# A change to a kernel

A Trainium2 kernel in raw Bass for eight cores. Each change is traced through the code before it is run; then its result is given, and at the end why.

## The inputs

From the reference program:

~~~python
kernel_name = 'mk_seq_preln_d1_jaxref_2048_43f538'
~~~

The reference program's inputs, by name, type and shape, before any split over the cores:

~~~text
L0_attn_x: float32 [4, 2048, 2048]
L0_attn_w_dq: float32 [2048, 768]
L0_attn_g_q: float32 [768]
L0_attn_w_uq: float32 [768, 3072]
L0_attn_w_dkv: float32 [2048, 512]
L0_attn_w_kr: float32 [2048, 64]
L0_attn_g_kv: float32 [512]
L0_attn_w_uk: float32 [512, 2048]
L0_attn_w_uv: float32 [512, 2048]
L0_attn_w_o: float32 [2048, 2048]
L0_ffn_wq_gate: int32 [5632, 2048]
L0_ffn_s_gate: float32 [5632]
L0_ffn_wq_up: int32 [5632, 2048]
L0_ffn_s_up: float32 [5632]
L0_ffn_wq_down: int32 [2048, 5632]
L0_ffn_s_down: float32 [2048]
~~~

## The kernel

This version passes the check below. Parts that the changes do not touch are left out, as marked.

~~~python
import math
import numpy as np
import ml_dtypes
import concourse.bass as bass
import concourse.mybir as mybir
from concourse.bass_utils import run_bass_kernel_spmd
F32 = mybir.dt.float32
BF16 = mybir.dt.bfloat16
I32 = mybir.dt.int32
AF = mybir.ActivationFunctionType
ALU = mybir.AluOpType
AX = mybir.AxisListType
S = 2048
DM = 2048
H = 16
NOPE = 128
RD = 64
VD = 128
QL = 768
KVL = 512
HID = 5632
NQ = 1024
NT = 16
SCALE = float(1.0 / math.sqrt(192.0))
LN_EPS = 1e-5
RMS_EPS = 1e-6
MAGIC = 8388608.0
NH = HID // 128
TOP = 229344
BASE = TOP - 201 * 1024
STG = 3
RING = 6
AHEAD = 4
UNITS = 24
NU = H * UNITS
KRING = 3
LOOK = 2
VP = VD + 2
ROOT_BITS = float(0x1FBD1DF5)
C_HI = 6.28125
C_MID = float(np.float32(2 * np.pi - C_HI))
C_LO = float(np.float64(2 * np.pi) - np.float64(C_HI) - np.float64(np.float32(C_MID)))
INV2PI = float(1.0 / (2 * np.pi))
LOG1E4_32 = float(np.log(10000.0) / 32.0)
class Count:
    def __init__(self, nc, name, table):
        self.guard = nc.semaphore(name)
        self.h = self.guard.__enter__()
        self.name, self.table, self.n = name, table, 0
    def up(self, *key, by=1):
        self.n += by
        self.table[(self.name,) + key] = self.n
        return self.h, by
    def dma(self, *key):
        return self.up(*key, by=16)
    def also(self, *key):
        self.table[(self.name,) + key] = self.n
    def at(self, *key):
        return self.h, self.table.get((self.name,) + key, 1)
    def now(self):
        return self.h, self.n
class Alloc:
    def __init__(self, nc):
        self.nc = nc
        self.guards = {}
        self.order = {}
        self.k = 0
    def put(self, name, g):
        t = g.__enter__()
        self.guards[name] = g
        self.order[name] = self.k
        self.k += 1
        return t
    def sb(self, name, shape, dt, side=None):
        return self.put(name, self.nc.sbuf_tensor("%s__%d" % (name, self.k), shape, dt, side=side))
    def ps(self, name, shape, dt=F32):
        return self.put(name, self.nc.psum_tensor("%s__%d" % (name, self.k), shape, dt))
    def free(self, *names):
        for name in sorted(names, key=lambda n: -self.order[n]):
            self.guards.pop(name).__exit__(None, None, None)
            self.order.pop(name)
class Mem:
    pass
def dram(nc):
    d = Mem()
    def inp(name, shape, dt=F32):
        return nc.dram_tensor(name, shape, dt, kind="ExternalInput").ap()
    d.x_own = inp("x_own", [NQ, DM])
    d.x_oth = inp("x_oth", [NQ, DM])
    d.pos = inp("pos", [128, NT])
# ... lines 91 to 106 left out
    d.y_out = nc.dram_tensor("y", [NQ, DM], F32, kind="ExternalOutput").ap()
    d.x1_scr = nc.dram_tensor("x1_scr", [NQ, DM], F32, kind="Internal").ap()
# ... lines 109 to 113 left out
    def at(name, shape, dt, kb):
        return nc.alloc_sbuf_tensor_at(name, shape, dt, offset=BASE + int((kb if kb < 64 else kb + 1) * 1024))
# ... lines 116 to 118 left out
    m.mask = sb("mask", [128, 64], BF16)
# ... lines 120 to 123 left out
    m.pos = sb("pos", [128, NT], F32)
    m.second = sb("second", [128, 1], F32)
    m.invf = sb("invf", [128, 32], F32)
    m.invfr = sb("invfr", [128, 32], F32)
    m.st = [sb("st%d" % i, [128, 32], F32) for i in range(3)]
# ... lines 129 to 138 left out
    m.ta, m.tk, m.t1, m.t2 = [at("trig%d" % i, [128, NT, 32], F32, 32 + 2 * i) for i in range(4)]
# ... lines 140 to 142 left out
    m.mdif = at("mdif", [128, 64], F32, 46.5)
# ... lines 144 to 148 left out
    m.cos = at("cos", [128, NT, 32], F32, 96)
    m.sin = at("sin", [128, NT, 32], F32, 98)
# ... lines 151 to 154 left out
    m.hT = [at("hT%d" % i, [128, 16, 128], BF16, 172 + 4 * i) for i in range(2)]
# ... lines 156 to 214 left out
        def c(name):
            self.every.append(Count(nc, name, table))
            return self.every[-1]
        self.pe, self.dve, self.act, self.pool = c("pe_done"), c("dve_done"), c("act_done"), c("pool_done")
        self.pos_in, self.gkv_in, self.small = c("pos_in"), c("gkv_in"), c("small_in")
        self.x_in = [c("x_in%d" % i) for i in range(6)]
        self.xr_in = [c("xr_in%d" % i) for i in range(2)]
        self.wkvr_in = [c("wkvr_in%d" % i) for i in range(4)]
# ... lines 223 to 233 left out
    def leave(self):
        for c in reversed(self.every):
            c.guard.__exit__(None, None, None)
def x_slot(n):
    return n % 4 if n < 8 else 4 + n % 2
def kv_bank(m, n):
    return m.ps_v[0] if n < 8 and n % 2 else m.ps_kv
def turned_count(s, n):
    return s.act if n < 8 else s.dve
def head_of(u):
    return u // UNITS
def slot_of(u):
    return 0 if u % UNITS < 8 else 1
def block_of(u):
    return u % UNITS if u % UNITS < 8 else u % UNITS - 8
def first_of(u):
    return u % UNITS in (0, 8)
def last_of(u):
    return u % UNITS in (7, UNITS - 1)
def pass_of(u):
    return 2 * head_of(u) + slot_of(u)
def is_masked(u):
    return slot_of(u) == 0 or block_of(u) >= 8
def start_of(u):
    return 64 * (block_of(u) % 8) if is_masked(u) else 0
def key_step(u):
    h, r = head_of(u), u % UNITS
    return (h + LOOK, {5: 0, 7: 1, 21: 2, 23: 3}[r]) if h < H - LOOK and r in (5, 7, 21, 23) else None
def norm_step(u):
    h, r = head_of(u), u % UNITS
    if r in (9, 11) and h < H - LOOK:
        return h + LOOK, (r - 9) // 2
    return (h - 1 + LOOK, 2 + r // 2) if r in (1, 3) and 1 <= h <= H - LOOK else None
def ctx_done(u):
    r = u % UNITS
    return 4 * head_of(u) + (3, 7, 19, 23).index(r) if r in (3, 7, 19, 23) else None
def ctx_turn(u):
    return ctx_done(u - 2) if u >= 2 else None
def ctx_bank(m, k):
    return m.ps_x[k // 2 % 2][k % 2]
def ctx_rows(m, k):
    return ctx_bank(m, k)[:, 0:2 * (VD + 1)].rearrange("p (c f) -> p c f", c=2)
def ctx_columns(m, k):
    return ctx_bank(m, k)[:, 260:388].bitcast(BF16)
def sync_program(e, d, m, s):
    def rows(n):
        src = d.x_oth if n < 8 else d.x_own
        e.dma_start(out=m.x[x_slot(n)][:, :], in_=src[(n % 8) * 128:(n % 8 + 1) * 128, :]).then_inc(*s.x_in[x_slot(n)].dma(n))
    rows(0)
    e.dma_start(out=m.pos[:, :], in_=d.pos).then_inc(*s.pos_in.dma("positions"))
    rows(1)
    e.dma_start(out=m.gkv[:, :], in_=d.g_kv_b).then_inc(*s.gkv_in.dma("g kv"))
    for n in range(2, NT):
        if 4 <= n < 8:
            e.wait_ge(*s.act.at("h", n - 4))
        elif n >= 10:
            e.wait_ge(*s.act.at("h", n - 2))
        rows(n)
        if n == 5:
            for out_t, in_t in ((m.second[:, :], d.second), (m.gq[:, :], d.g_q_b),
                                (m.sgate_c[:, :], d.s_gate_t), (m.sup_c[:, :], d.s_up_t)):
                e.dma_start(out=out_t, in_=in_t).then_inc(*s.small.dma("constants"))
    for h in range(H):
        e.wait_ge(*s.dve.at("bound", h))
        e.dma_start(out=m.qpe[64:65, h, :], in_=m.bnd[h:h + 1, :]).then_inc(*s.bound_in.dma(h))
    sync_second(e, d, m, s)
def gpsimd_program(e, d, m, s):
    pool = s.pool
    e.iota(m.invfr[:, :], [[1, 32]], base=0, channel_multiplier=0,
           allow_small_or_imprecise_dtypes=True).then_inc(*pool.up("iota freq"))
    e.iota(m.idif[:, :], [[-1, 128]], base=0, channel_multiplier=1,
           allow_small_or_imprecise_dtypes=True).then_inc(*pool.up("iota identity"))
    e.iota(m.mdif[:, :], [[1, 64]], base=0, channel_multiplier=-1,
           allow_small_or_imprecise_dtypes=True).then_inc(*pool.up("iota mask"))
    for i in range(4):
        e.dma_start(out=m.wkvr[:, 4 * i:4 * i + 4, :], in_=d.w_kvr[:, 4 * i:4 * i + 4, :]).then_inc(*s.wkvr_in[i].dma("kvr"))
    e.wait_ge(*s.pe.at("kv", 0))
    for i in range(4):
        e.dma_start(out=m.wcq[:, 4 * i:4 * i + 4, :], in_=d.w_cq[:, 4 * i:4 * i + 4, :]).then_inc(*s.wcq_in[i].dma("cq"))
    e.wait_ge(*s.pe.at("kv", 5))
    e.dma_start(out=m.wuv[:, :, :], in_=d.w_uv).then_inc(*s.wuv_in.dma("uv"))
    e.wait_ge(*s.pe.at("projected", NT - 1))
    e.dma_start(out=m.wq[0][:, :, :], in_=d.w_uq_pe).then_inc(*s.wq_in[0].dma("pe"))
    e.dma_start(out=m.wq[1][:, :, :], in_=d.w_uq_no[0, :, :, :]).then_inc(*s.wq_in[1].dma("no", 0))
# ... lines 318 to 322 left out
    for t in range(8):
# ... lines 324 to 328 left out
        e.tensor_tensor(m.qr[b][:, :, 0, :], qa[:, :, 0, :], qb[:, :, 1, :], ALU.subtract).then_inc(*pool.up("q lower", t))
        e.tensor_tensor(m.qr[b][:, :, 1, :], qa[:, :, 1, :], qb[:, :, 0, :], ALU.add).then_inc(*pool.up("q rotated", t))
    e.wait_ge(*s.pe.at("q pe", 7))
    for g in range(2):
        e.dma_start(out=m.wuk[g][:, :, :], in_=d.w_uk[g, :, :, :]).then_inc(*s.wuk_in[g].dma(g))
    for i in range(NU):
        if is_masked(i):
# ... lines 336 to 340 left out
            e.wait_ge(*s.act.at("exp", i))
            e.tensor_tensor(m.p[i % 4][:, a0:a0 + 64], m.p[i % 4][:, a0:a0 + 64], m.mask[:, :], ALU.mult).then_inc(*pool.up("masked", i))
        h = head_of(i)
        if i % UNITS == 10:
# ... lines 345 to 355 left out
def tensor_program(t, d, m, s):
    pe = s.pe
    def turn(n):
        t.wait_ge(*s.act.at("h", n))
        if n == 0:
            t.wait_ge(*s.dve.at("identity"))
        else:
            t.wait_ge(*s.dve.at("hT", n - 1))
            t.wait_ge(*s.act.at("hT", n - 1))
        for c in range(16):
            i = t.transpose(m.ps_h[:, c, :], m.h[n % 2][:, c * 128:(c + 1) * 128], m.iden[:, :])
            if c in (7, 15):
                i.then_inc(*pe.up("turned", n, c // 8))
    def project_kv(n):
        t.wait_ge(*s.dve.at("hT", n))
        t.wait_ge(*s.act.at("hT", n))
        if n >= 2:
            t.wait_ge(*s.dve.at("kv", n - 2 if n < 9 else n - 1))
        for c in range(16):
            if n == 0 and c % 4 == 0:
                t.wait_ge(*s.wkvr_in[c // 4].at("kvr"))
            i = t.matmul(kv_bank(m, n)[:, :], m.hT[n % 2][:, c, :], m.wkvr[:, c, 0:KVL], start=(c == 0), stop=(c == 15))
        i.then_inc(*pe.up("kv", n))
    def project_rest(n):
        hT = m.hT[n % 2]
        if n:
            t.wait_ge(*s.dve.at("k rotated", n - 1))
        if n >= 8:
            if n > 8:
                t.wait_ge(*s.dve.at("cq", n - 1))
            for c in range(16):
                if n == 8 and c % 4 == 0:
                    t.wait_ge(*s.wcq_in[c // 4].at("cq"))
                t.matmul(m.ps_cq[:, 0:512], hT[:, c, :], m.wcq[:, c, 0:512], start=(c == 0), stop=(c == 15))
                t.matmul(m.ps_cq[:, 512:QL], hT[:, c, :], m.wcq[:, c, 512:QL], start=(c == 0), stop=(c == 15))
        for c in range(16):
            i = t.matmul(m.ps_cq[:, QL:QL + RD], hT[:, c, :], m.wkvr[:, c, KVL:KVL + RD], start=(c == 0), stop=(c == 15))
        i.then_inc(*pe.up("projected", n))
    def turn_kv(n):
        t.wait_ge(*s.dve.at("kv", n))
        t.wait_ge(*s.dve.at("k rotated", n))
        if n > 8:
            t.wait_ge(*s.dve.at("cqT", n - 1))
        elif n:
            t.wait_ge(*s.act.at("kvT", n - 1))
        for c in range(4):
            t.transpose(m.ps_t[:, c, :], m.kvn[n % 2][:, c * 128:(c + 1) * 128], m.iden[:, :])
        t.transpose(m.ps_t[0:64, 4, :], m.kvn[n % 2][:, KVL:KVL + RD], m.iden[:, :]).then_inc(*pe.up("kv turned", n))
    def turn_cq(n):
        t.wait_ge(*s.dve.at("cq", n))
        t.wait_ge(*s.dve.at("kvT", n))
        for c in range(6):
            i = t.transpose(m.ps_t[:, c, :], m.cqn[n % 2][:, c * 128:(c + 1) * 128], m.iden[:, :])
        i.then_inc(*pe.up("cq turned", n))
    def values(pair, part):
        t.wait_ge(*s.dve.at("kvT", 8 + pair))
        if pair == 0:
            t.wait_ge(*s.wuv_in.at("uv"))
        kc = 2 * pair + part
        for hg in range(4):
            n = kc * 4 + hg
            if n >= 2:
                t.wait_ge(*(s.act if n % 2 else s.dve).at("v", n - 2))
            for c in range(4):
                i = t.matmul(m.ps_v[n % 2][:, :], m.kvT[:, c, kc * 128:(kc + 1) * 128], m.wuv[:, c, hg * 512:(hg + 1) * 512],
                             start=(c == 0), stop=(c == 3))
            i.then_inc(*pe.up("v", n))
    turn(0)
    for n in range(8):
        turn(n + 1)
        project_kv(n)
        project_rest(n)
        if n:
            turn_kv(n - 1)
    for n in range(8, NT):
        if n + 1 < NT:
            turn(n + 1)
        turn_kv(n - 1)
        project_kv(n)
        if n >= 10:
            values(n - 10, 0)
        project_rest(n)
        if n > 8:
            turn_cq(n - 1)
# ... lines 440 to 447 left out
    def rotated_part(n):
        if n:
            t.wait_ge(*s.dve.at("q products", n - 1))
        else:
            t.wait_ge(*s.wq_in[0].at("pe"))
            t.wait_ge(*s.dve.at("cqT", NT - 1))
            t.wait_ge(*s.act.at("v", 63))
        qp = m.ps_qp[:, :, :].rearrange("p g f -> p (g f)")
# ... lines 456 to 460 left out
    def turn_queries(n):
        t.wait_ge(*s.pool.at("q rotated", n))
        if n:
            t.wait_ge(*s.act.at("q pe", n - 1))
        else:
            t.wait_ge(*s.dve.at("k pe max", 1))
        rows = m.qr[n % 2][:, :, :, :].rearrange("p h two f -> p h (two f)")
        for h in range(H):
            i = t.transpose(m.ps_qt[:, h, :], rows[:, h, :], m.iden[:, :])
        i.then_inc(*pe.up("q turned", n))
# ... lines 471 to 491 left out
    def query_norms(h):
        for n in range(2):
            t.wait_ge(*s.act.at("q squares", h, n))
            if h == 0:
                t.wait_ge(*s.dve.at("k pe max", 0))
            elif h == 8:
                t.wait_ge(*s.act.at("q length", 0))
            t.matmul(m.ps_nq[:, n * 512:(n + 1) * 512], m.pick[:, 15 - h:143 - h], m.qsq[n][:, :],
                     start=(h % 8 == 0), stop=(h % 8 == 7)).then_inc(*pe.up("q norms", h, n))
    def rotated_norms():
        t.wait_ge(*s.dve.at("q pe sums", 7))
        for n in range(8):
            t.matmul(m.ps_nq[0:16, n * 128:(n + 1) * 128], m.qs[:, n, :], m.iden[:, :], start=False, stop=False)
    def rotated_key_norms():
        t.wait_ge(*s.act.at("k pe squares"))
        after = m.ps_qt[0:16, :, :].rearrange("p h f -> p (h f)").bitcast(F32)
        for n in range(4):
            out = (m.ps_nq[0:16, :] if n < 2 else after)[:, n % 2 * 512:(n % 2 + 1) * 512]
            t.matmul(out, m.ones_16[:, :], m.kpe_sq[:, n * 512:(n + 1) * 512], start=True, stop=True).then_inc(*pe.up("k pe norms", n))
# ... lines 511 to 519 left out
    def project_keys(h, n, out):
        g = h // 4
        if h % 4 == 0 and n == 0:
            t.wait_ge(*s.wuk_in[g % 2].at(g))
        for c in range(4):
            i = t.matmul(out, m.wuk[g % 2][:, c, (h % 4) * 128:(h % 4 + 1) * 128], m.kvT[:, c, n * 512:(n + 1) * 512],
                         start=(c == 0), stop=(c == 3))
        i.then_inc(*pe.up("k", h, n))
    def key_norms(h, n, out):
        t.wait_ge(*s.dve.at("k squares", h, n))
        t.matmul(out, m.pick[:, 15 - h:143 - h], m.ksq[:, n * 512:(n + 1) * 512], start=True, stop=True).then_inc(*pe.up("k norms", h, n))
    def first_norms(j):
        if j:
            t.wait_ge(*s.dve.at("k max", (j - 1) // 4, (j - 1) % 4))
        key_norms(j // 4, j % 4, m.ps_k[1][:, :])
# ... lines 535 to 550 left out
    def turn_context(k):
        t.wait_ge(*s.dve.at("ctx rows", k))
        for c in range(2):
            i = t.transpose(ctx_columns(m, k)[:, c * 128:(c + 1) * 128], m.cn[k % 2][:, c, :], m.iden[:, :])
        i.then_inc(*pe.up("ctx turned", k))
# ... lines 556 to 601 left out
def vector_program(v, d, m, s):
    dve = s.dve
    def after():
        v.wait_ge(*dve.now())
    v.memset(m.ones_16[:, :], 1.0).then_inc(*dve.up("ones"))
    v.memset(m.pick[:, :], 0.0).then_inc(*dve.up("zeros"))
    v.memset(m.epsln[:, :], LN_EPS).then_inc(*dve.up("eps"))
    v.memset(m.epsrms[:, :], RMS_EPS).then_inc(*dve.up("eps"))
    v.memset(m.kpe[64:65, :], 1.0).then_inc(*dve.up("ones row"))
    after()
    v.memset(m.pick[:, 15:16], 1.0).then_inc(*dve.up("pick"))
    v.wait_ge(*s.pool.at("iota mask"))
    v.tensor_scalar(m.iden[:, :], m.idif[:, :], 0.0, None, ALU.is_equal).then_inc(*dve.up("identity"))
    v.wait_ge(*s.act.at("freq"))
    v.wait_ge(*s.pos_in.at("positions"))
    for n in range(NT):
        v.tensor_scalar(m.ta[:, n, :], m.invf[:, :], m.pos[:, n:n + 1], None, ALU.mult).then_inc(*dve.up("angle"))
    after()
    v.tensor_scalar(m.tk[:, :, :], m.ta[:, :, :], INV2PI, None, ALU.mult).then_inc(*dve.up("turns"))
    after()
    v.tensor_scalar(m.tk[:, :, :], m.tk[:, :, :], MAGIC, None, ALU.add).then_inc(*dve.up("turns up"))
    after()
    v.tensor_scalar(m.tk[:, :, :], m.tk[:, :, :], -MAGIC, None, ALU.add).then_inc(*dve.up("turns whole"))
    for part in (C_HI, C_MID, C_LO):
        after()
        v.tensor_scalar(m.t1[:, :, :], m.tk[:, :, :], part, None, ALU.mult).then_inc(*dve.up("part"))
        after()
        v.tensor_sub(m.ta[:, :, :], m.ta[:, :, :], m.t1[:, :, :]).then_inc(*dve.up("reduced"))
    v.wait_ge(*s.act.at("sine"))
    v.tensor_mul(m.t1[:, :, :], m.tk[:, :, :], m.tk[:, :, :]).then_inc(*dve.up("sine squared"))
    def stats(n):
        st = m.st[n % 3]
        v.wait_ge(*s.x_in[x_slot(n)].at(n))
        if n >= 3:
            v.wait_ge(*s.act.at("h", n - 3))
        for j in range(4):
            v.bn_stats(st[:, 6 * j:6 * j + 6], m.x[x_slot(n)][:, j * 512:(j + 1) * 512]).then_inc(*dve.up("stats", n, j))
        after()
        v.bn_aggr(st[:, 24:26], st[:, 0:24]).then_inc(*dve.up("var", n))
        v.wait_ge(*s.act.at("dev", n))
        v.reciprocal(st[:, 27:28], st[:, 26:27]).then_inc(*dve.up("rdev", n))
        after()
        v.tensor_scalar(st[:, 28:29], st[:, 24:25], st[:, 27:28], -1.0, ALU.mult, ALU.mult).then_inc(*dve.up("shift", n))
    def turned_left(n):
        v.wait_ge(*s.pe.at("turned", n, 0))
        if n >= 2:
            v.wait_ge(*s.pe.at("projected", n - 2))
        v.tensor_copy(m.hT[n % 2][:, 0:8, :], m.ps_h[:, 0:8, :]).then_inc(*dve.up("hT", n))
    def kv_rows(n):
        rs = m.rs[n % 2]
        v.wait_ge(*s.act.at("kv dev", n))
        v.reciprocal(rs[:, 4:5], rs[:, 2:3]).then_inc(*dve.up("kv rdev", n))
        after()
        if n >= 2:
            v.wait_ge(*s.pe.at("kv turned", n - 2))
        v.scalar_tensor_tensor(m.kvn[n % 2][:, 0:KVL], kv_bank(m, n)[:, :], rs[:, 4:5], m.gkv[:, :],
                               ALU.mult, ALU.mult).then_inc(*dve.up("kv", n))
    def rotate_key(n):
        v.wait_ge(*(s.act.at("cq dev", n) if n >= 8 else s.pe.at("projected", n)))
        kr = m.ps_cq[:, QL:QL + RD].rearrange("p (two f) -> p two f", two=2)
        v.tensor_tensor(m.ra[:, 0:2, :], kr, m.cos[:, n, :].unsqueeze(1).to_broadcast([128, 2, 32]), ALU.mult).then_inc(*dve.up("k cos", n))
        v.tensor_tensor(m.ra[:, 2:4, :], kr, m.sin[:, n, :].unsqueeze(1).to_broadcast([128, 2, 32]), ALU.mult).then_inc(*dve.up("k sin", n))
        after()
        v.tensor_sub(m.kvn[n % 2][:, KVL:KVL + 32], m.ra[:, 0, :], m.ra[:, 3, :]).then_inc(*dve.up("k lower", n))
        v.tensor_add(m.kvn[n % 2][:, KVL + 32:KVL + 64], m.ra[:, 1, :], m.ra[:, 2, :]).then_inc(*dve.up("k rotated", n))
    def cq_rows(n):
        rs = m.rs[n % 2]
        v.reciprocal(rs[:, 5:6], rs[:, 3:4]).then_inc(*dve.up("cq rdev", n))
        after()
        if n >= 10:
            v.wait_ge(*s.pe.at("cq turned", n - 2))
        v.scalar_tensor_tensor(m.cqn[n % 2][:, :], m.ps_cq[:, 0:QL], rs[:, 5:6], m.gq[:, :],
                               ALU.mult, ALU.mult).then_inc(*dve.up("cq", n))
    def cq_columns(n):
        v.wait_ge(*s.pe.at("cq turned", n))
        v.tensor_copy(m.cqT[:, :, (n - 8) * 128:(n - 7) * 128], m.ps_t[:, 0:6, :]).then_inc(*dve.up("cqT", n))
    def value_rows(n):
        kc, hg = n // 4, n % 4
        v.wait_ge(*s.pe.at("v", n))
        v.tensor_copy(m.v[:, hg * 4:(hg + 1) * 4, kc, 0:VD], m.ps_v[0][:, :].rearrange("p (h f) -> p h f", h=4)).then_inc(*dve.up("v", n))
    stats(0)
    turned_left(0)
    stats(1)
    v.wait_ge(*s.gkv_in.at("g kv"))
    v.wait_ge(*s.act.at("trig"))
    v.tensor_mul(m.tk[:, :, :], m.tk[:, :, :], m.t2[:, :, :]).then_inc(*dve.up("half sine"))
    after()
    v.tensor_scalar(m.tk[:, :, :], m.tk[:, :, :], 2.0, None, ALU.mult).then_inc(*dve.up("sine 2"))
    v.tensor_scalar(m.t2[:, :, :], m.t1[:, :, :], -2.0, 1.0, ALU.mult, ALU.add).then_inc(*dve.up("cosine 2"))
    after()
    v.tensor_mul(m.t1[:, :, :], m.tk[:, :, :], m.t2[:, :, :]).then_inc(*dve.up("half sine 4"))
    after()
    v.tensor_mul(m.t2[:, :, :], m.tk[:, :, :], m.tk[:, :, :]).then_inc(*dve.up("sine 2 squared"))
    after()
    v.tensor_scalar(m.sin[:, :, :], m.t1[:, :, :], 2.0, None, ALU.mult).then_inc(*dve.up("sin"))
    v.tensor_scalar(m.cos[:, :, :], m.t2[:, :, :], -2.0, 1.0, ALU.mult, ALU.add).then_inc(*dve.up("cos"))
    for n in range(8):
        turned_left(n + 1)
        stats(n + 2)
        kv_rows(n)
        rotate_key(n)
        if n == 0:
            v.tensor_scalar(m.mask[0:64, :], m.mdif[0:64, :], 0.0, None, ALU.is_ge).then_inc(*dve.up("mask own"))
        if n == 7:
            v.wait_ge(*s.small.at("constants"))
            v.tensor_scalar(m.mask[64:128, :], m.mdif[64:128, :], 0.0, m.second[64:128, 0:1], ALU.mult, ALU.add).then_inc(*dve.up("mask"))
    for n in range(8, NT):
        if n + 1 < NT:
            turned_left(n + 1)
        if n > 8:
            kv_columns(v.tensor_copy, v, m, s, dve, n - 1)
        if n + 2 < NT:
            stats(n + 2)
        j = (n - 10) * 8
        if n >= 10:
            value_rows(j)
        kv_rows(n)
        if n >= 10:
            value_rows(j + 2)
        if n > 8:
            cq_columns(n - 1)
        if n >= 10:
            value_rows(j + 4)
        rotate_key(n)
        if n >= 10:
            value_rows(j + 6)
        cq_rows(n)
    kv_columns(v.tensor_copy, v, m, s, dve, NT - 1)
    for j in range(48, 56, 2):
        value_rows(j)
    cq_columns(NT - 1)
    for j in range(56, 64, 2):
        value_rows(j)
    def query_sums(n):
        v.wait_ge(*s.act.at("q pe squares", n))
        v.reduce_sum(m.qsf[:, n % 2, :], m.qrs[n % 2][:, :, :], AX.X).then_inc(*dve.up("q pe sums of", n))
        after()
        v.tensor_copy(m.qs[:, n, :], m.qsf[:, n % 2, :]).then_inc(*dve.up("q pe sums", n))
    def query_rows(h):
        v.wait_ge(*s.pe.at("q", 2 * h))
        v.tensor_copy(m.q[:, h, 0:512], m.ps_q[0 if h < 8 else (2 * h) % 4][:, :]).then_inc(*dve.up("q", 2 * h))
    def rotated_key_max():
        for i in range(2):
            ps = m.ps_qt[0:16, :, :].rearrange("p h f -> p (h f)").bitcast(F32) if i else m.ps_nq[0:16, :]
            v.wait_ge(*s.pe.at("k pe norms", 2 * i + 1))
            v.reduce_max(m.kmx[:, 20 + i:21 + i], ps, AX.X).then_inc(*dve.up("k pe max", i))
        after()
        v.reduce_max(m.kmx[:, 22:23], m.kmx[:, 20:22], AX.X).then_inc(*dve.up("k pe max of all"))
    for n in range(8):
# ... lines 751 to 753 left out
        v.tensor_tensor(m.qa[:, :, :], m.ps_qp[:, :, :], m.cos[:, 8 + n, :].unsqueeze(1).to_broadcast([128, 32, 32]),
                        ALU.mult).then_inc(*dve.up("q cos", n))
        v.tensor_tensor(m.qb[:, :, :], m.ps_qp[:, :, :], m.sin[:, 8 + n, :].unsqueeze(1).to_broadcast([128, 32, 32]),
                        ALU.mult).then_inc(*dve.up("q products", n))
        query_rows(n)
        if n:
# ... lines 760 to 763 left out
    def key_squares(h, n):
        sl = slice(n * 512, (n + 1) * 512)
        v.wait_ge(*s.act.at("k", h, n))
        if h:
            v.wait_ge(*s.pe.at("k norms", h - 1, n))
        v.tensor_tensor(m.ksq[:, sl], m.kno[h % KRING][:, sl], m.kno[h % KRING][:, sl], ALU.mult).then_inc(*dve.up("k squares", h, n))
    def key_max(h, n, ps):
        v.wait_ge(*s.pe.at("k norms", h, n))
        v.reduce_max(m.kmx[:, n:n + 1], ps, AX.X).then_inc(*dve.up("k max", h, n))
    def bound(h):
# ... lines 774 to 778 left out
        after()
        v.tensor_scalar(z.bitcast(I32), k2.bitcast(I32), 0.5, ROOT_BITS, ALU.mult, ALU.add).then_inc(*dve.up("root guess", h))
        after()
        v.reciprocal(r, z).then_inc(*dve.up("over guess", h))
        after()
        v.scalar_tensor_tensor(w, k2, r, z, ALU.mult, ALU.add).then_inc(*dve.up("root", h))
        after()
        if h:
            v.wait_ge(*s.bound_in.at(h - 1))
        if h in (0, 8):
            v.wait_ge(*s.act.at("q length", h // 8))
        v.tensor_scalar(m.bnd[:, :], m.qn[h // 8][:, :], w, -0.51, ALU.mult, ALU.mult).then_inc(*dve.up("bound", h))
    for h in range(8, H):
        j = h - 8
# ... lines 793 to 799 left out
    bound(1)
    def normalise(k):
        v.reciprocal(m.rec[k % 2][:, :], ctx_rows(m, k)[:, :, VD]).then_inc(*dve.up("one over sum", k))
        after()
        if k >= 2:
            v.wait_ge(*s.pe.at("ctx turned", k - 2))
        v.tensor_tensor(m.cn[k % 2][:, :, :], ctx_rows(m, k)[:, :, 0:VD],
                        m.rec[k % 2][:, :].unsqueeze(2).to_broadcast([128, 2, VD]), ALU.mult).then_inc(*dve.up("ctx rows", k))
    for u in range(NU):
        if u and key_step(u - 1) is not None:
# ... lines 810 to 821 left out
def context_columns(v, m, s, k):
    v.wait_ge(*s.pe.at("ctx turned", k))
    q0 = k % 4 * 256
    v.tensor_copy(m.q[:, k // 4, q0:q0 + 256], ctx_columns(m, k)).then_inc(*s.dve.up("ctx", k))
def kv_columns(copy, e, m, s, count, n):
    off, c0 = (64, n * 256) if n < 8 else (0, (n - 8) * 256)
    e.wait_ge(*s.pe.at("kv turned", n))
    copy(m.kvT[:, :, c0:c0 + 256].rearrange("p c (b k) -> p c b k", b=2)[:, :, :, off:off + 64],
         m.ps_t[:, 0:4, :].rearrange("p c (b k) -> p c b k", b=2)).then_inc(*count.up("kvT rows", n))
    copy(m.kpe[0:64, c0:c0 + 256].rearrange("p (b k) -> p b k", b=2)[:, :, off:off + 64],
         m.ps_t[0:64, 4, :].rearrange("p (b k) -> p b k", b=2)).then_inc(*count.up("kvT", n))
def scalar_program(a, d, m, s):
    act = s.act
    def after():
        a.wait_ge(*act.now())
    a.wait_ge(*s.pool.at("iota freq"))
    a.activation(m.invf[:, :], m.invfr[:, :], AF.Exp, scale=-LOG1E4_32).then_inc(*act.up("freq"))
    a.wait_ge(*s.dve.at("reduced"))
    a.activation(m.tk[:, :, :], m.ta[:, :, :], AF.Sin, scale=0.25).then_inc(*act.up("sine"))
    def deviation(n):
        st = m.st[n % 3]
        a.wait_ge(*s.dve.at("var", n))
        a.activation(st[:, 26:27], st[:, 25:26], AF.Sqrt, bias=m.epsln[:, 0:1]).then_inc(*act.up("dev", n))
    def normalise(n):
        st = m.st[n % 3]
        a.wait_ge(*s.dve.at("shift", n))
        if n >= 2:
            a.wait_ge(*s.pe.at("turned", n - 2, 1))
        a.activation(m.h[n % 2][:, :], m.x[x_slot(n)][:, :], AF.Identity, bias=st[:, 28:29], scale=st[:, 27:28]).then_inc(*act.up("h", n))
    def turned_right(n):
        a.wait_ge(*s.pe.at("turned", n, 1))
        if n >= 2:
            a.wait_ge(*s.pe.at("projected", n - 2))
        a.activation(m.hT[n % 2][:, 8:16, :], m.ps_h[:, 8:16, :], AF.Copy).then_inc(*act.up("hT", n))
    def copy(out, in_):
        return a.activation(out, in_, AF.Copy)
    def kv_root(n):
        rs = m.rs[n % 2]
        a.wait_ge(*s.pe.at("kv", n))
        if n >= 2:
            a.wait_ge(*s.pe.at("kv turned", n - 2))
        a.activation(m.kvn[n % 2][:, 0:KVL], kv_bank(m, n)[:, :], AF.Square, accum_out=rs[:, 0:1]).then_inc(*act.up("kv squares", n))
        after()
        a.activation(rs[:, 2:3], rs[:, 0:1], AF.Sqrt, scale=1.0 / KVL, bias=m.epsrms[:, 0:1]).then_inc(*act.up("kv dev", n))
    def cq_root(n):
        rs = m.rs[n % 2]
        a.wait_ge(*s.pe.at("projected", n))
        if n >= 10:
            a.wait_ge(*s.pe.at("cq turned", n - 2))
        a.activation(m.cqn[n % 2][:, :], m.ps_cq[:, 0:QL], AF.Square, accum_out=rs[:, 1:2]).then_inc(*act.up("cq squares", n))
        after()
        a.activation(rs[:, 3:4], rs[:, 1:2], AF.Sqrt, scale=1.0 / QL, bias=m.epsrms[:, 0:1]).then_inc(*act.up("cq dev", n))
    def value_rows(n):
        kc, hg = n // 4, n % 4
        a.wait_ge(*s.pe.at("v", n))
        a.activation(m.v[:, hg * 4:(hg + 1) * 4, kc, 0:VD], m.ps_v[1][:, :].rearrange("p (h f) -> p h f", h=4), AF.Copy).then_inc(*act.up("v", n))
    deviation(0)
    normalise(0)
    turned_right(0)
    deviation(1)
    normalise(1)
    a.wait_ge(*s.dve.at("sine squared"))
    a.activation(m.t2[:, :, :], m.t1[:, :, :], AF.Sqrt, bias=1.0, scale=-1.0).then_inc(*act.up("trig"))
    for n in range(8):
        turned_right(n + 1)
        deviation(n + 2)
        normalise(n + 2)
        kv_root(n)
        if n:
            kv_columns(copy, a, m, s, act, n - 1)
    kv_columns(copy, a, m, s, act, 7)
    for n in range(8, NT):
        if n + 1 < NT:
            turned_right(n + 1)
        if n + 2 < NT:
            deviation(n + 2)
        j = (n - 10) * 8
        if n >= 10:
            value_rows(j + 1)
        kv_root(n)
        if n >= 10:
            value_rows(j + 3)
# ... lines 904 to 909 left out
    for j in range(49, 64, 2):
        value_rows(j)
    a.wait_ge(*s.dve.at("kvT", NT - 1))
    a.activation(m.kpe_sq[:, :], m.kpe[0:64, :], AF.Square).then_inc(*act.up("k pe squares"))
    def rotated_squares(n):
        a.wait_ge(*s.pool.at("q rotated", n))
        if n >= 2:
            a.wait_ge(*s.dve.at("q pe sums", n - 2))
        a.activation(m.qrs[n % 2][:, :, :], m.qr[n % 2][:, :, :, :].rearrange("p h two f -> p h (two f)"),
                     AF.Square).then_inc(*act.up("q pe squares", n))
    def rotated_columns(n):
        a.wait_ge(*s.pe.at("q turned", n))
        if n == 0:
            a.wait_ge(*s.pe.at("k pe norms", 3))
        a.activation(m.qpe[0:64, :, n * 128:(n + 1) * 128], m.ps_qt[:, :, :], AF.Copy).then_inc(*act.up("q pe", n))
    def query_rows(h):
        a.wait_ge(*s.pe.at("q", 2 * h + 1))
        a.activation(m.q[:, h, 512:1024], m.ps_q[1 if h < 8 else (2 * h + 1) % 4][:, :], AF.Copy).then_inc(*act.up("q", 2 * h + 1))
        for n in (1, 0):
            if n:
                after()
            else:
                a.wait_ge(*s.dve.at("q", 2 * h))
            if h:
                a.wait_ge(*s.pe.at("q norms", h - 1, n))
            a.activation(m.qsq[n][:, :], m.q[:, h, n * 512:(n + 1) * 512], AF.Square).then_inc(*act.up("q squares", h, n))
# ... lines 936 to 944 left out
    def query_lengths(g):
        a.wait_ge(*s.pe.at("q norms", 8 * g + 7, 1))
        a.activation(m.qn[g][:, :], m.ps_nq[0:16, :], AF.Sqrt).then_inc(*act.up("q length", g))
    def key_rows(h, n, ps):
        a.wait_ge(*s.pe.at("k", h, n))
        a.activation(m.kno[h % KRING][:, n * 512:(n + 1) * 512], ps, AF.Copy).then_inc(*act.up("k", h, n))
# ... lines 951 to 956 left out
    for i in range(NU + 2):
        if i < NU:
            a0 = start_of(i)
            a.wait_ge(*s.pe.at("scores", i))
            if i >= 4:
                a.wait_ge(*s.pe.at("values", i - 4))
            a.activation(m.p[i % 4][:, a0:512], m.ps_s[i % 3][:, a0:512], AF.Exp, scale=SCALE).then_inc(*act.up("exp", i))
        if i >= 2 and key_step(i - 2) is not None:
            key_rows(*key_step(i - 2), m.ps_f[:, :])
    scalar_second(a, d, m, s)
def ring_free(s, i):
    return s.pe.at("used", i - RING)
def sync_second(e, d, m, s):
    def weights(i):
        if i == 0:
            e.wait_ge(*s.pe.at("scores", 12 * UNITS - 1))
        if i >= STG:
            e.wait_ge(*s.dve.at("cast", i - STG))
        if i < 2 * NH:
            src = (d.wg if i % 2 == 0 else d.wu)[i // 2, :, :]
        else:
            src = d.wd[(i - 2 * NH) // 11, (i - 2 * NH) % 11, :, :]
        e.dma_start(out=m.stg[i % STG][:, :], in_=src).then_inc(*s.stg_in[i % STG].dma(i))
# ... lines 980 to 1016 left out
def o_bank(tt, ds):
    return (tt * 4 + ds + 2) % 6
def tensor_second(t, d, m, s):
    pe = s.pe
    def turn(tt):
        t.wait_ge(*s.act.at("ln2 h", tt))
        if tt:
            t.wait_ge(*s.dve.at("h2T", tt - 1))
            t.wait_ge(*s.act.at("h2T", tt - 1))
        for c in range(16):
            i = t.transpose(m.ps_t2[:, c, :], m.h2[tt % 2][:, c * 128:(c + 1) * 128], m.iden[:, :])
            if c in (7, 15):
                i.then_inc(*pe.up("h2 turned", tt, c // 8))
    def turn_context(k):
        t.wait_ge(*s.dve.at("ctx rows", k))
        for c in range(2):
            i = t.transpose(ctx_columns(m, k)[:, c * 128:(c + 1) * 128], m.cn[k % 2][:, c, :], m.iden[:, :])
        i.then_inc(*pe.up("ctx turned", k))
# ... lines 1035 to 1053 left out
    def gate_up(hc, which, nt):
        g = 2 * hc + which
        pp = (m.ps_up if which else m.ps_gate)[hc % 2]
        for c in range(16):
            i = t.matmul(pp[:, nt * 512:(nt + 1) * 512], m.ring[g % RING][:, c * 128:(c + 1) * 128],
                         m.h2T[:, c:c + 1, nt * 512:(nt + 1) * 512], start=(c == 0), stop=(c == 15))
        return i
# ... lines 1061 to 1063 left out
    for which in range(2):
# ... lines 1065 to 1070 left out
        for which in range(2):
# ... lines 1072 to 1080 left out
    for ds in range(4):
        g0 = 2 * NH + ds * 11
        def part(s0, s1, tt):
            for sec in range(s0, s1):
                for j in range(4):
                    hc = sec * 4 + j
                    i = t.matmul(m.ps_y[tt][:, :], m.act[hc][:, tt * 128:(tt + 1) * 128],
                                 m.ring[(g0 + sec) % RING][:, j * 512:(j + 1) * 512], start=(hc == 0), stop=(hc == NH - 1))
            return i
# ... lines 1090 to 1111 left out
        for tt in range(8):
            part(9, 11, tt).then_inc(*pe.up("y", ds * 8 + tt))
        pe.also("used", g0 + 9)
        pe.also("used", g0 + 10)
def vector_second(v, d, m, s):
    dve = s.dve
    def cast(i):
        v.wait_ge(*s.stg_in[i % STG].at(i))
        if i >= RING:
            v.wait_ge(*ring_free(s, i))
        v.tensor_scalar(m.ring[i % RING][:, :], m.stg[i % STG][:, :], -128.0, None, ALU.add).then_inc(*dve.up("cast", i))
    for tt in range(8):
        b = tt % 2
        st = m.st2[b]
        for ds in range(4):
# ... lines 1127 to 1131 left out
            v.wait_ge(*dve.now())
            v.bn_stats(st[:, ds * 6:(ds + 1) * 6], xp).then_inc(*dve.up("x1 stats", tt, ds))
            if tt == 0 and ds == 0:
                context_columns(v, m, s, 4 * H - 1)
        v.wait_ge(*dve.now())
        v.bn_aggr(st[:, 24:26], st[:, 0:24]).then_inc(*dve.up("ln2 var", tt))
        if tt:
            h2t_left(v, m, s, tt - 1)
        if tt < AHEAD:
            cast(tt)
        v.wait_ge(*s.act.at("ln2 dev", tt))
        v.reciprocal(st[:, 27:28], st[:, 26:27]).then_inc(*dve.up("ln2 rdev", tt))
        v.wait_ge(*dve.now())
        v.tensor_scalar(st[:, 28:29], st[:, 24:25], st[:, 27:28], -1.0, ALU.mult, ALU.mult).then_inc(*dve.up("ln2 shift", tt))
    h2t_left(v, m, s, 7)
    for hc in range(NH):
# ... lines 1148 to 1151 left out
        v.scalar_tensor_tensor(m.act[hc][:, :], m.ps_up[hc % 2][:, :], m.sup_c[:, hc:hc + 1], m.gate[hc % 2][:, :],
                               ALU.mult, ALU.mult).then_inc(*dve.up("act", hc))
    v.wait_ge(*s.s_down_in.at("s_down"))
    for ds in range(4):
# ... lines 1156 to 1169 left out
def h2t_left(v, m, s, tt):
    v.wait_ge(*s.pe.at("h2 turned", tt, 0))
    v.tensor_copy(m.h2T[:, 0:8, tt * 128:(tt + 1) * 128], m.ps_t2[:, 0:8, :]).then_inc(*s.dve.up("h2T", tt))
def scalar_second(a, d, m, s):
    act = s.act
    def h2t_right(tt):
        a.wait_ge(*s.pe.at("h2 turned", tt, 1))
        a.activation(m.h2T[:, 8:16, tt * 128:(tt + 1) * 128], m.ps_t2[:, 8:16, :], AF.Copy).then_inc(*act.up("h2T", tt))
    for tt in range(8):
        b = tt % 2
        st = m.st2[b]
        a.wait_ge(*s.dve.at("ln2 var", tt))
        a.activation(st[:, 26:27], st[:, 25:26], AF.Sqrt, bias=m.epsln[:, 0:1]).then_inc(*act.up("ln2 dev", tt))
        a.wait_ge(*s.dve.at("ln2 shift", tt))
        if tt >= 2:
            a.wait_ge(*s.pe.at("h2 turned", tt - 2, 1))
        a.activation(m.h2[b][:, :], m.x1t[b][:, :], AF.Identity, bias=st[:, 28:29],
                     scale=st[:, 27:28]).then_inc(*act.up("ln2 h", tt))
        if tt:
            h2t_right(tt - 1)
    h2t_right(7)
    for hc in range(NH):
# ... lines 1192 to 1194 left out
        a.activation(m.gate[hc % 2][:, :], m.ps_gate[hc % 2][:, :], AF.Silu,
                     scale=m.sgate_c[:, hc:hc + 1]).then_inc(*act.up("silu", hc))
def lay_out(table):
    nc = bass.Bass("TRN2", target_bir_lowering=False)
    d, m, s = dram(nc), memory(nc), Signals(nc, table)
    with nc.Block() as block:
        block.sync(lambda e: sync_program(e, d, m, s))
        block.tensor(lambda e: tensor_program(e, d, m, s))
        block.vector(lambda e: vector_program(e, d, m, s))
        block.scalar(lambda e: scalar_program(e, d, m, s))
        block.gpsimd(lambda e: gpsimd_program(e, d, m, s))
    s.leave()
    return nc
def build_nc():
    table = {}
    lay_out(table)
    return lay_out(table)
def up_tiles(w):
    w = np.asarray(w, dtype=np.int32).reshape(NH, 128, 16, 128)
    return np.ascontiguousarray(w.transpose(0, 3, 2, 1)).reshape(NH, 128, DM)
def down_tiles(w):
    w = np.asarray(w, dtype=np.int32).reshape(4, 512, 11, 4, 128)
    return np.ascontiguousarray(w.transpose(0, 2, 4, 3, 1)).reshape(4, 11, 128, 2048)
# ... lines 1218 to 1248 left out
    for core in range(8):
        b, half = core // 2, core % 2
        own, oth = strips[:, half, :].reshape(-1), strips[:, 1 - half, :].reshape(-1)
# ... lines 1252 to 1260 left out
    for core in range(8):
# ... lines 1262 to 1265 left out
~~~

## The check

Each version is built for the chip and then run in the instruction-level simulator with its race detector on. The run must end, and the outputs must be finite and agree with the reference within bounds. A version can fail by a data race, a semaphore race, a deadlock, NaN or inf, wrong values, a read of memory that it has not written, or a refusal by the build. The simulator fills memory that was never written with NaN and refuses most reads of bytes that still belong to an earlier tile.

## Change 1, to the kernel above

~~~diff
--- before.py
+++ after.py
@@ -281,10 +281,13 @@
         e.dma_start(out=m.x[x_slot(n)][:, :], in_=src[(n % 8) * 128:(n % 8 + 1) * 128, :]).then_inc(*s.x_in[x_slot(n)].dma(n))
     rows(0)
     e.dma_start(out=m.pos[:, :], in_=d.pos).then_inc(*s.pos_in.dma("positions"))
+    e.wait_ge(*s.x_in[0].at(0))
     rows(1)
     e.dma_start(out=m.gkv[:, :], in_=d.g_kv_b).then_inc(*s.gkv_in.dma("g kv"))
     for n in range(2, NT):
-        if 4 <= n < 8:
+        if n < 4:
+            e.wait_ge(*s.wkvr_in[2 * n - 3].at("kvr"))
+        elif n < 8:
             e.wait_ge(*s.act.at("h", n - 4))
         elif n >= 10:
             e.wait_ge(*s.act.at("h", n - 2))
@@ -305,6 +308,7 @@
            allow_small_or_imprecise_dtypes=True).then_inc(*pool.up("iota identity"))
     e.iota(m.mdif[:, :], [[1, 64]], base=0, channel_multiplier=-1,
            allow_small_or_imprecise_dtypes=True).then_inc(*pool.up("iota mask"))
+    e.wait_ge(*s.x_in[0].at(0))
     for i in range(4):
         e.dma_start(out=m.wkvr[:, 4 * i:4 * i + 4, :], in_=d.w_kvr[:, 4 * i:4 * i + 4, :]).then_inc(*s.wkvr_in[i].dma("kvr"))
     e.wait_ge(*s.pe.at("kv", 0))
@@ -366,16 +370,18 @@
             i = t.transpose(m.ps_h[:, c, :], m.h[n % 2][:, c * 128:(c + 1) * 128], m.iden[:, :])
             if c in (7, 15):
                 i.then_inc(*pe.up("turned", n, c // 8))
-    def project_kv(n):
-        t.wait_ge(*s.dve.at("hT", n))
-        t.wait_ge(*s.act.at("hT", n))
-        if n >= 2:
-            t.wait_ge(*s.dve.at("kv", n - 2 if n < 9 else n - 1))
-        for c in range(16):
-            if n == 0 and c % 4 == 0:
-                t.wait_ge(*s.wkvr_in[c // 4].at("kvr"))
+    def project_kv(n, c0=0, c1=16):
+        if c0 == 0:
+            t.wait_ge(*s.dve.at("hT", n))
+            t.wait_ge(*s.act.at("hT", n))
+            if n >= 2:
+                t.wait_ge(*s.dve.at("kv", n - 2 if n < 9 else n - 1))
+        if n == 0:
+            t.wait_ge(*s.wkvr_in[c0 // 4].at("kvr"))
+        for c in range(c0, c1):
             i = t.matmul(kv_bank(m, n)[:, :], m.hT[n % 2][:, c, :], m.wkvr[:, c, 0:KVL], start=(c == 0), stop=(c == 15))
-        i.then_inc(*pe.up("kv", n))
+        if c1 == 16:
+            i.then_inc(*pe.up("kv", n))
     def project_rest(n):
         hT = m.hT[n % 2]
         if n:
@@ -421,12 +427,19 @@
                              start=(c == 0), stop=(c == 3))
             i.then_inc(*pe.up("v", n))
     turn(0)
-    for n in range(8):
+    turn(1)
+    for c in range(0, 16, 4):
+        project_kv(0, c, c + 4)
+        project_kv(1, c, c + 4)
+    project_rest(0)
+    turn(2)
+    project_rest(1)
+    turn_kv(0)
+    for n in range(2, 8):
         turn(n + 1)
         project_kv(n)
         project_rest(n)
-        if n:
-            turn_kv(n - 1)
+        turn_kv(n - 1)
     for n in range(8, NT):
         if n + 1 < NT:
             turn(n + 1)
@@ -612,24 +625,33 @@
     v.memset(m.pick[:, 15:16], 1.0).then_inc(*dve.up("pick"))
     v.wait_ge(*s.pool.at("iota mask"))
     v.tensor_scalar(m.iden[:, :], m.idif[:, :], 0.0, None, ALU.is_equal).then_inc(*dve.up("identity"))
-    v.wait_ge(*s.act.at("freq"))
-    v.wait_ge(*s.pos_in.at("positions"))
-    for n in range(NT):
-        v.tensor_scalar(m.ta[:, n, :], m.invf[:, :], m.pos[:, n:n + 1], None, ALU.mult).then_inc(*dve.up("angle"))
-    after()
-    v.tensor_scalar(m.tk[:, :, :], m.ta[:, :, :], INV2PI, None, ALU.mult).then_inc(*dve.up("turns"))
-    after()
-    v.tensor_scalar(m.tk[:, :, :], m.tk[:, :, :], MAGIC, None, ALU.add).then_inc(*dve.up("turns up"))
-    after()
-    v.tensor_scalar(m.tk[:, :, :], m.tk[:, :, :], -MAGIC, None, ALU.add).then_inc(*dve.up("turns whole"))
-    for part in (C_HI, C_MID, C_LO):
-        after()
-        v.tensor_scalar(m.t1[:, :, :], m.tk[:, :, :], part, None, ALU.mult).then_inc(*dve.up("part"))
-        after()
-        v.tensor_sub(m.ta[:, :, :], m.ta[:, :, :], m.t1[:, :, :]).then_inc(*dve.up("reduced"))
-    v.wait_ge(*s.act.at("sine"))
-    v.tensor_mul(m.t1[:, :, :], m.tk[:, :, :], m.tk[:, :, :]).then_inc(*dve.up("sine squared"))
-    def stats(n):
+    def angles():
+        v.wait_ge(*s.act.at("freq"))
+        v.wait_ge(*s.pos_in.at("positions"))
+        v.tensor_tensor(m.ta[:, :, :], m.invf[:, :].unsqueeze(1).to_broadcast([128, NT, 32]),
+                        m.pos[:, :].unsqueeze(2).to_broadcast([128, NT, 32]), ALU.mult).then_inc(*dve.up("angle"))
+        after()
+        v.tensor_scalar(m.tk[:, :, :], m.ta[:, :, :], INV2PI, None, ALU.mult).then_inc(*dve.up("turns"))
+        after()
+        v.tensor_scalar(m.tk[:, :, :], m.tk[:, :, :], MAGIC, None, ALU.add).then_inc(*dve.up("turns up"))
+        after()
+        v.tensor_scalar(m.tk[:, :, :], m.tk[:, :, :], -MAGIC, None, ALU.add).then_inc(*dve.up("turns whole"))
+        for part in (C_HI, C_MID, C_LO):
+            after()
+            v.scalar_tensor_tensor(m.ta[:, :, :], m.tk[:, :, :], -part, m.ta[:, :, :], ALU.mult, ALU.add).then_inc(*dve.up("reduced"))
+    def sine_squared():
+        v.wait_ge(*s.act.at("sine"))
+        v.tensor_mul(m.t1[:, :, :], m.tk[:, :, :], m.tk[:, :, :]).then_inc(*dve.up("sine squared"))
+    def sine_tables():
+        v.wait_ge(*s.act.at("trig"))
+        v.scalar_tensor_tensor(m.tk[:, :, :], m.tk[:, :, :], 2.0, m.t2[:, :, :], ALU.mult, ALU.mult).then_inc(*dve.up("sine 2"))
+        v.tensor_scalar(m.ta[:, :, :], m.t1[:, :, :], -2.0, 1.0, ALU.mult, ALU.add).then_inc(*dve.up("cosine 2"))
+        after()
+        v.scalar_tensor_tensor(m.sin[:, :, :], m.tk[:, :, :], 2.0, m.ta[:, :, :], ALU.mult, ALU.mult).then_inc(*dve.up("sin"))
+        v.tensor_mul(m.t1[:, :, :], m.tk[:, :, :], m.tk[:, :, :]).then_inc(*dve.up("sine 2 squared"))
+        after()
+        v.tensor_scalar(m.cos[:, :, :], m.t1[:, :, :], -2.0, 1.0, ALU.mult, ALU.add).then_inc(*dve.up("cos"))
+    def moments(n):
         st = m.st[n % 3]
         v.wait_ge(*s.x_in[x_slot(n)].at(n))
         if n >= 3:
@@ -638,6 +660,8 @@
             v.bn_stats(st[:, 6 * j:6 * j + 6], m.x[x_slot(n)][:, j * 512:(j + 1) * 512]).then_inc(*dve.up("stats", n, j))
         after()
         v.bn_aggr(st[:, 24:26], st[:, 0:24]).then_inc(*dve.up("var", n))
+    def shift(n):
+        st = m.st[n % 3]
         v.wait_ge(*s.act.at("dev", n))
         v.reciprocal(st[:, 27:28], st[:, 26:27]).then_inc(*dve.up("rdev", n))
         after()
@@ -679,39 +703,45 @@
         kc, hg = n // 4, n % 4
         v.wait_ge(*s.pe.at("v", n))
         v.tensor_copy(m.v[:, hg * 4:(hg + 1) * 4, kc, 0:VD], m.ps_v[0][:, :].rearrange("p (h f) -> p h f", h=4)).then_inc(*dve.up("v", n))
-    stats(0)
+    moments(0)
+    shift(0)
+    moments(1)
+    shift(1)
+    angles()
     turned_left(0)
-    stats(1)
+    turned_left(1)
+    sine_squared()
+    moments(2)
+    shift(2)
+    sine_tables()
+    moments(3)
     v.wait_ge(*s.gkv_in.at("g kv"))
-    v.wait_ge(*s.act.at("trig"))
-    v.tensor_mul(m.tk[:, :, :], m.tk[:, :, :], m.t2[:, :, :]).then_inc(*dve.up("half sine"))
-    after()
-    v.tensor_scalar(m.tk[:, :, :], m.tk[:, :, :], 2.0, None, ALU.mult).then_inc(*dve.up("sine 2"))
-    v.tensor_scalar(m.t2[:, :, :], m.t1[:, :, :], -2.0, 1.0, ALU.mult, ALU.add).then_inc(*dve.up("cosine 2"))
-    after()
-    v.tensor_mul(m.t1[:, :, :], m.tk[:, :, :], m.t2[:, :, :]).then_inc(*dve.up("half sine 4"))
-    after()
-    v.tensor_mul(m.t2[:, :, :], m.tk[:, :, :], m.tk[:, :, :]).then_inc(*dve.up("sine 2 squared"))
-    after()
-    v.tensor_scalar(m.sin[:, :, :], m.t1[:, :, :], 2.0, None, ALU.mult).then_inc(*dve.up("sin"))
-    v.tensor_scalar(m.cos[:, :, :], m.t2[:, :, :], -2.0, 1.0, ALU.mult, ALU.add).then_inc(*dve.up("cos"))
-    for n in range(8):
+    v.tensor_scalar(m.mask[0:64, :], m.mdif[0:64, :], 0.0, None, ALU.is_ge).then_inc(*dve.up("mask own"))
+    kv_rows(0)
+    rotate_key(0)
+    shift(3)
+    turned_left(2)
+    moments(4)
+    kv_rows(1)
+    rotate_key(1)
+    for n in range(2, 8):
+        shift(n + 2)
         turned_left(n + 1)
-        stats(n + 2)
+        if n < 7:
+            moments(n + 3)
         kv_rows(n)
         rotate_key(n)
-        if n == 0:
-            v.tensor_scalar(m.mask[0:64, :], m.mdif[0:64, :], 0.0, None, ALU.is_ge).then_inc(*dve.up("mask own"))
         if n == 7:
             v.wait_ge(*s.small.at("constants"))
             v.tensor_scalar(m.mask[64:128, :], m.mdif[64:128, :], 0.0, m.second[64:128, 0:1], ALU.mult, ALU.add).then_inc(*dve.up("mask"))
+            moments(10)
     for n in range(8, NT):
         if n + 1 < NT:
             turned_left(n + 1)
         if n > 8:
             kv_columns(v.tensor_copy, v, m, s, dve, n - 1)
         if n + 2 < NT:
-            stats(n + 2)
+            shift(n + 2)
         j = (n - 10) * 8
         if n >= 10:
             value_rows(j)
@@ -726,6 +756,8 @@
         if n >= 10:
             value_rows(j + 6)
         cq_rows(n)
+        if n + 3 < NT:
+            moments(n + 3)
     kv_columns(v.tensor_copy, v, m, s, dve, NT - 1)
     for j in range(48, 56, 2):
         value_rows(j)
@@ -836,8 +868,6 @@
         a.wait_ge(*act.now())
     a.wait_ge(*s.pool.at("iota freq"))
     a.activation(m.invf[:, :], m.invfr[:, :], AF.Exp, scale=-LOG1E4_32).then_inc(*act.up("freq"))
-    a.wait_ge(*s.dve.at("reduced"))
-    a.activation(m.tk[:, :, :], m.ta[:, :, :], AF.Sin, scale=0.25).then_inc(*act.up("sine"))
     def deviation(n):
         st = m.st[n % 3]
         a.wait_ge(*s.dve.at("var", n))
@@ -875,20 +905,34 @@
         kc, hg = n // 4, n % 4
         a.wait_ge(*s.pe.at("v", n))
         a.activation(m.v[:, hg * 4:(hg + 1) * 4, kc, 0:VD], m.ps_v[1][:, :].rearrange("p (h f) -> p h f", h=4), AF.Copy).then_inc(*act.up("v", n))
+    def trig():
+        a.wait_ge(*s.dve.at("reduced"))
+        a.activation(m.tk[:, :, :], m.ta[:, :, :], AF.Sin, scale=0.25).then_inc(*act.up("sine"))
     deviation(0)
     normalise(0)
-    turned_right(0)
     deviation(1)
     normalise(1)
+    turned_right(0)
+    turned_right(1)
+    trig()
     a.wait_ge(*s.dve.at("sine squared"))
     a.activation(m.t2[:, :, :], m.t1[:, :, :], AF.Sqrt, bias=1.0, scale=-1.0).then_inc(*act.up("trig"))
-    for n in range(8):
+    deviation(2)
+    normalise(2)
+    deviation(3)
+    kv_root(0)
+    kv_root(1)
+    normalise(3)
+    turned_right(2)
+    deviation(4)
+    kv_columns(copy, a, m, s, act, 0)
+    for n in range(2, 8):
+        normalise(n + 2)
         turned_right(n + 1)
-        deviation(n + 2)
-        normalise(n + 2)
+        if n < 7:
+            deviation(n + 3)
         kv_root(n)
-        if n:
-            kv_columns(copy, a, m, s, act, n - 1)
+        kv_columns(copy, a, m, s, act, n - 1)
     kv_columns(copy, a, m, s, act, 7)
     for n in range(8, NT):
         if n + 1 < NT:
~~~

### Trace

**Step 1. Hunks in order.**
- Sync: waits for `x_in[0]` before `rows(1)`, and for `wkvr_in[1]` and `wkvr_in[3]` before `rows(2)` and `rows(3)`.
- Pool: waits for `x_in[0]` before the four `wkvr` loads.
- PE: `project_kv` can run in quarters. Items 0 and 1 interleave into `ps_kv` and `ps_v[0]`, and the first trips are unrolled.
- DVE setup: becomes `angles`, `sine_squared` and `sine_tables`. Fused ops appear, and `ta` is now rewritten late.
- `stats` splits into `moments` and `shift`, on `st[n % 3]`.
- DVE order: reordered, with `moments` one item earlier.
- ACT: `Sin` moved, first trips unrolled, `deviation` one item earlier.

**Step 2. Do the load gates close a cycle?** Sync issues x0 and pos, then waits for `x_in[0]` >= 16, which x0 alone gives. Pool's iotas precede its own wait, which x0 also meets. The four `wkvr` loads follow with no further gate. For n=2 the index is 2*2-3=1, for n=3 it is 3; both exist and carry key `"kvr"`. Nothing on this path needs compute, so there is no cycle.

**Step 3. Can x4's increment meet Pool's wait on `x_in[0]`?** x4 raises the same semaphore to 32. Sync issues x4 after its wait on `wkvr_in[3]`, whose DMA Pool issues after passing its own wait. It also follows `h 0`, which follows DVE's wait. The first 16 have therefore landed and been waited on before x4 starts. The Trainium skill's DMA page warns of two DMAs in flight sharing one semaphore; here they are never both in flight.

**Step 4. PE quarters.** Calls are (0,0,4), (1,0,4), … (0,12,16), (1,12,16). `start` holds only at c=0 and `stop` only at c=15. `kv 0` is raised on item 0's c=15 and `kv 1` on item 1's. Two groups are open at once: would a `first_mm` clear the other's bits? The PSUM page says that clearing covers one 2 KiB bank. Outputs are `ps_kv` and `ps_v[0]`, each 512 fp32, a full bank, so the groups are apart. Item 0 waits for `wkvr_in[c0 // 4]`, indices 0 to 3, and item 1's same quarter comes behind that wait on PE. Both `hT` waits stand at c0=0.

**Step 5. PE buffers.** `turn(1)` rewrites `ps_h` after both `hT 0` signals; `turn(2)` after both `hT 1`. `hT[0]` is rewritten by item 2 only after `projected 0`, and `hT[1]` by item 3 after `projected 1`. `project_rest(1)` rewrites `ps_cq` after `k rotated 0`. `project_kv(2)` into `ps_kv` waits for `kv 0`, which itself follows ACT's `kv dev 0`. `turn_kv(1)` waits for ACT `kvT 0`. The banks are all handed over.

**Step 6. First trips, is there a deadlock?** DVE: moments 0, shift 0, moments 1, shift 1, angles, left 0, left 1. ACT: freq, dev 0, h 0, dev 1, h 1, right 0, right 1, Sin. `turned 1` needs both copies of item 0; both precede the item 1 copies. Sin needs `reduced`, already issued. DVE's `sine_squared` waits for Sin, ACT then makes `t2`. ACT dev 2 needs moments 2, after `sine_squared`. DVE shift 2, sine tables, moments 3 follow. ACT h 2, dev 3, roots 0 and 1 need `kv 0` and `kv 1`, which PE reaches. DVE rows 0 and key 0 need `kv dev 0` and `projected 0`; shift 3 needs dev 3. ACT h 3 follows it. PE `turn(2)` needs only h 2. ACT right 2, then dev 4, needs moments 4, which needs DVE left 2 and x4. `kv turned 0` needs `k rotated 0`, already behind. Every wait points backwards.

**Step 7. Middle and last trips.** At n=2: shift 4, left 3, moments 5 (waits h 2), rows 2. ACT: h 4, right 3, dev 5, root 2. PE's `turn(3)` needs h 3 and both `hT 2`. At n=6: moments 9 needs h 6, made at ACT's n=4. At n=7: shift 9 needs dev 9, made at ACT's n=6; moments 10 needs x10, gated by h 8, also ACT's n=6. `n < 7` stops deviations at 9, and the later loop starts `deviation(10)` at n=8, matching `shift(10)`. At the end of n=8 moments 11 needs h 8 and x11 (h 9). At n=12 moments 15 is last, and shift 15 falls at n=13. Each of 0 to 15 occurs once. The printed ACT loop stops short of its later `normalise(n + 2)`: lines 904 to 909 are left out and unchanged.

**Step 8. Is `st` overwritten early?** Item n+3 shares `st` with n. `moments(n+3)` waits for `h n`, after both the shift and its ACT reader. `deviation(n+3)` waits for `var n+3`, behind `rdev n` on DVE. Three slots still suffice.

**Step 9. Trig arithmetic.** The broadcast product is [128,16,32] from both operands, fp32 in SBUF. Each reduction does `ta = tk*(-part)+ta`, equal to the old subtraction, with `after()` before it. `at("reduced")` takes the third count. With s=sin(x/4) and t2=cos(x/4), `tk`=2·s·t2=sin(x/2), and `ta`=1-2s²=cos(x/2). Then `sin`=2·tk·ta, `t1`=tk² and `cos`=1-2·t1. These are correct.

**Step 10. Same-engine hazards there.** The VectorE page warns that program order does not protect a read after write. `after()` precedes `sin` and the `t1` rewrite, and another precedes `cos`. `t1` from `sine_squared` is covered by the `trig` wait. `cos` and `sin` reach `rotate_key(0)` behind `after()` in `moments(3)`. `shift(3)` reads `var 3` through the `dev 3` wait. `ra` reuse has an `after()` from a shift between keys. The in-place operands coincide exactly, without a partial overlap.

**Step 11. Does late `ta` collide with an alias?** `ta` sits at 32 KiB; its last old reader was Sin, and it is now written after the `trig` wait. Most placements in `memory` are left out. By the printed order, x8 and x9 follow h 3, which follows `sine_tables`; `kvn` is first written by `kv_root(0)`, after `dev 3`, also later. The `wcq` load follows `kv 0`, not ordered with `sine_tables`; the old `tk`, `t1` and `t2` were equally unordered with it, so an overlap would have to hit `ta` alone. No printed line shows one.

**Step 12. Forecast.** No printed line yields a fault. The riskiest accesses are the late `ta` write, ordered after its Sin reader by `v.wait_ge(*s.act.at("trig"))`, and the open groups in `ps_kv` and `ps_v[0]`, apart by bank. The remaining risk is unseen placement. The version is expected to pass.

Verdict before the run: it passes the check (chance of passing: 88 in 100).

### Result

The version passed the check. It also gave the right result on a Trainium2 chip.

## Why change 1 passed

A near version failed with a data race:

~~~text
RaceCondition: Single-core race (core 0)
WRITE(trig3_54) without proper synchronization with prior op READ(trig3_54) which is DVE instruction #39, but this WRITE is only synchronized with DVE instructions through #37.
Prior Instruction I-11740 : DVE TensorScalarPtr out=[dt.float32@trig1_52_set:[[512, 128], [1, 512]]] in=[dt.float32@trig1_52_set:[[512, 128], [1, 512]], 2, dt.float32@trig3_54_set:[[512, 128], [1, 512]]] op0=AluOpType.mult reverse0=False op1=AluOpType.mult reverse1=False apply_transpose=False is_tensor_scalar_addr=False is_scalar_tensor_tensor=True is_tensor_tensor_scan=False negate_second_output=False  update:S[dve_done]++1
[cut]
~~~

From that version to this one:

~~~diff
--- before.py
+++ after.py
@@ -646,7 +646,7 @@
         v.wait_ge(*s.act.at("trig"))
         v.scalar_tensor_tensor(m.tk[:, :, :], m.tk[:, :, :], 2.0, m.t2[:, :, :], ALU.mult, ALU.mult).then_inc(*dve.up("sine 2"))
-        v.tensor_scalar(m.t2[:, :, :], m.t1[:, :, :], -2.0, 1.0, ALU.mult, ALU.add).then_inc(*dve.up("cosine 2"))
-        after()
-        v.scalar_tensor_tensor(m.sin[:, :, :], m.tk[:, :, :], 2.0, m.t2[:, :, :], ALU.mult, ALU.mult).then_inc(*dve.up("sin"))
+        v.tensor_scalar(m.ta[:, :, :], m.t1[:, :, :], -2.0, 1.0, ALU.mult, ALU.add).then_inc(*dve.up("cosine 2"))
+        after()
+        v.scalar_tensor_tensor(m.sin[:, :, :], m.tk[:, :, :], 2.0, m.ta[:, :, :], ALU.mult, ALU.mult).then_inc(*dve.up("sin"))
         v.tensor_mul(m.t1[:, :, :], m.tk[:, :, :], m.tk[:, :, :]).then_inc(*dve.up("sine 2 squared"))
         after()
~~~

The easiest place to break is `sine_tables`. Its first op reads `m.t2` as a full tensor operand (`"sine 2"`), and `"cosine 2"` follows with no wait between them.

The near version let `"cosine 2"` write `m.t2`. The message names that pair: the WRITE to `trig3_54` against the TensorScalarPtr that reads it, DVE instruction #39. Counting `dve.up` calls gives 7 in setup, 21 after `shift(1)`, 28 after the last `"reduced"`, 31 after `"sine squared"`, 37 at `"rdev"` of item 2, 38 at `"shift"` and 39 at `"sine 2"`. The last DVE self-wait was the `after()` in `shift(2)`, so the write was ordered only through #37.

This version writes `m.ta`, which `"sine 2"` does not touch. Its last outside reader is ACT's Sin, and `v.wait_ge(*s.act.at("trig"))` stands behind that. The following `after()` orders `"cosine 2"` before `"sin"`.

In the old kernel an `after()` after `"half sine"` separated the read of `m.t2` from its overwrite.

The deciding rule comes from the message: a DVE write needs a wait or an explicit drain covering the earlier DVE read of the same bytes. The VectorE page measures only read-after-write. Whether the near version would go wrong on a chip was not run.

The trace in hindsight. The forecast was right. Steps 9 to 11 decided it; step 12 named the key access, the late `ta` write behind the `"trig"` wait. Step 10 quoted the read-after-write warning and checked two overwrites, the `t1` rewrite and the reuse of `ra`, but never asked why `m.t2` is no longer the output, which is the overwrite the near version shows. Its remark that a shift supplies the `after()` between keys does not hold for keys 13 to 14 and 14 to 15, where no `shift` runs; there the `after()` in `kv_rows` covers `ra`.

Step 6 is false at "PE `turn(2)` needs only h 2": `turn` with n = 2 also waits for `hT` 1 on both DVE and ACT. Both are issued before `h` 2, so no cycle results.

The counts in step 7 recount correctly. Step 11 rested on placements left out of `memory`; the pass settles that doubt for the simulator. Step 7 leaned on the left-out ACT lines for the remaining `normalise` calls, and the run bears that out.

To carry over. When VectorE ops are fused and an `after()` between them is dropped, check each output against the tensors the preceding unwaited op still reads, as well as those it writes. Count `dve.up` calls back to the last wait that covers that reader.
